# A change to a kernel

A Trainium2 kernel in raw Bass. Each change is traced through the code before it is run; then its result is given, and at the end why.

## The inputs

From the reference program:

~~~python
kernel_name = 'mk_vit_tower_d1_tok_img768_r4_b7b4ca'
~~~

The reference program's inputs, by name, type and shape:

~~~text
x: float32 [16, 3, 96, 96]
L0_tok_W: float32 [192, 768]
L0_tok_b: float32 [192]
L0_attn_w_in: float32 [192, 768]
L0_attn_b_in: float32 [768]
L0_attn_w_filt: float32 [64, 192]
L0_attn_b_filt: float32 [192]
L0_attn_w_short: float32 [192, 1, 3]
L0_attn_b_short: float32 [192]
L0_attn_w_out: float32 [192, 192]
L0_attn_b_out: float32 [192]
L0_ffn_router_w: float32 [192, 8]
L0_ffn_router_b: float32 [8]
L0_ffn_w1: float32 [8, 192, 288]
L0_ffn_b1: float32 [8, 288]
L0_ffn_w2: float32 [8, 288, 192]
L0_ffn_b2: float32 [8, 192]
~~~

## The kernel

This version passes the check below. Parts that the changes do not touch are left out, as marked.

~~~python
import math
import concourse.bass as bass
from concourse import mybir
from contextlib import ExitStack
D = 192
DA, DB = 128, 64
IMAGES, SEQ = 16, 36
TOK = IMAGES * SEQ
TT = [(s, min(128, TOK - s)) for s in range(0, TOK, 128)]
NT = len(TT)
PIX = 768
KP = PIX // 128
PAIRS = IMAGES // 2
PTOK = 2 * SEQ
POINTS = 54
PF = 2 * POINTS
HALF = TOK // 2
HIM = IMAGES // 2
TAPS = 64
E = 8
HID = 288
HC = E * HID // 128
SPREAD_TILES = [(2 * e, 2 * e + 1) for e in range(E)] + [(j,) for j in range(2 * E, HC)]
GATE_COL = [(192, 128), (320, 128), (448, 128), (576, 128), (704, 64)]
P_BZA, P_BZB, P_BV1A, P_BV2A, P_BV2B, P_WSA, P_WSB, P_BSA, P_BSB, P_B1 = 0, 1, 2, 3, 4, 5, 8, 11, 12, 13
NPAR = P_B1 + HC
CHUNKS = [(0, 1), (2, 3, 4)]
EPS = 1e-5
W2_STEPS = {3: 1, 6: 2, 8: 3, 10: 4, 12: 5}
W1_STEP = 4
LN2_STEPS = {1: 2, 2: 3, 4: 4}
ROUTE_STEP = 10
PIECES = 6
W1P = HC * 128 // PIECES
W2P = HC // PIECES
WARM = 9
GE_RING, RING = 5, 6
AHEAD = 5
FOLD = [(HC - 2, HC - 1), (HC - 7, HC - 6, HC - 3)]
ACC_BANK = [(2, 3, 3, 5, 4), (4, 2, 2, 3, 5)]
TR2_BANK = (4, 2, 4, 5, 4)
MERGE_BANK = (2, 3, 2, 3, 4)
TR2_LAG = 5
HIGH_LAG, DOWN_LAG = 2, 5
ROWS128 = dict(ident=128, tokb=D, par=NPAR, iota=E, rb=E, rw=2 * E)
ROWS65 = dict(waug=D, basis=2 * PF)
ROWS108 = dict(fwd=PF, inv=2 * PTOK)
LATE128 = dict(wo_a=D, wo_b=D)
def columns(pack):
    at, found = 0, {}
    for name, width in pack.items():
        found[name] = slice(at, at + width)
        at += width
    return found
def build(nc, xt, tokw, win, binx, rows128, rows65, rows108, late128, b2, w1, w2, c_sel, out):
    f32, f32r, u32 = mybir.dt.float32, mybir.dt.float32r, mybir.dt.uint32
    ALU, ACT, AX = mybir.AluOpType, mybir.ActivationFunctionType, mybir.AxisListType
    ctx = ExitStack()
    with ctx:
        def sb(name, shape, dt=f32):
            return ctx.enter_context(nc.sbuf_tensor(name, shape, dt))
        def sem(name):
            return ctx.enter_context(nc.semaphore(name))
        x_s = sb("x_s", [128, KP * TOK])
        tokw_s = sb("tokw_s", [128, KP, D])
        win_s = sb("win_s", [128, 2, 4 * D])
        win_h = sb("win_h", [128, 2, 4 * D], f32r)
        win_l = sb("win_l", [128, 4 * D], f32r)
        pk128 = sb("pk128", [128, sum(ROWS128.values())])
        pk65 = sb("pk65", [TAPS + 1, sum(ROWS65.values())])
        pk108 = sb("pk108", [PF, sum(ROWS108.values())])
        pkl = sb("pkl", [128, sum(LATE128.values())])
        at = columns(ROWS128)
        ident_s, tokb_s, par_s, iota_s, rb_s = (pk128[:, at[n]] for n in ("ident", "tokb", "par", "iota", "rb"))
        rw_s = pk128[:, at["rw"]].rearrange("p (a e) -> p a e", a=2)
        at = columns(ROWS65)
        waug_s = pk65[:, at["waug"]]
        basis_s = pk65[:, at["basis"]].rearrange("p (a r) -> p a r", a=2)
        at = columns(ROWS108)
        fwd_s = pk108[:PTOK + 1, at["fwd"]]
        inv_s = pk108[:, at["inv"]].rearrange("p (a t) -> p a t", a=2)
        at = columns(LATE128)
        woa_s, wob_s = pkl[:, at["wo_a"]], pkl[:, at["wo_b"]]
        rw_hl = sb("rw_hl", [128, 2, 2, E], f32r)
        stage = sb("stage", [128, PIECES, 2 * W1P])
        w1_h = sb("w1_h", [128, 2, HC * 128], f32r)
        w1_l = sb("w1_l", [128, HC * 128], f32r)
        stage2 = sb("stage2", [128, PIECES, W2P * D])
        w2_hl = sb("w2_hl", [128, HC, 2, D], f32r)
        b2_s = sb("b2_s", [2 * E, D])
        b2_hl = sb("b2_hl", [128, 2, D], f32r)
        sel_r = sb("sel_r", [128, len(SPREAD_TILES) * 128], f32r)
        eps_s = sb("eps_s", [128, 1])
        scrap = sb("scrap", [128, 4])
        minus_half = sb("minus_half", [128, 1])
        euler = sb("euler", [128, E * len(CHUNKS[-1])])
        idle = sb("idle", [128, 512], mybir.dt.bfloat16)
        h_s = sb("h_s", [128, NT, D])
        h2_s = sb("h2_s", [128, NT, D])
        o_s = h_s
        st = [sb(f"st{n}", [128, NT, 6]) for n in range(2)]
        mv = [sb(f"mv{n}", [128, NT, 2]) for n in range(2)]
        sd = [sb(f"sd{n}", [128, NT]) for n in range(2)]
        rs = [sb(f"rs{n}", [128, NT]) for n in range(2)]
        xn = sb("xn", [128, NT, 2 * DA])
        xt32 = sb("xt32", [128, 2, TOK])
        xth = sb("xth", [128, 2, TOK], f32r)
        xtl = sb("xtl", [128, 2, TOK], f32r)
        spec_s = sb("spec_s", [PF, 2, D])
        xp_s = win_s[:PTOK + 1, :, :].rearrange("p a n -> p (a n)").rearrange("p (g d) -> p g d", d=D)
        p_s = [x_s[:PF, n * PAIRS * D:(n + 1) * PAIRS * D].rearrange("p (g d) -> p g d", d=D) for n in range(2)]
        zs_a = sb("zs_a", [DA, 2, HALF])
        zs_b = sb("zs_b", [128, 2, HALF])
        u_a = g_a = zs_a
        u_b = sb("u_b", [DB, 2, HALF])
        g_b = u_b
        xs_a = sb("xs_a", [DA, TOK])
        xs_b = sb("xs_b", [DB, TOK])
        yt_a = y_a = sb("y_a", [DA, TOK])
        yt_b = y_b = sb("y_b", [128, TOK])
        tokw_flat = tokw_s[:, :, :].rearrange("p a d -> p (a d)")
        outer_s = sb("outer_s", [128, 4 * HALF])
        outer = [[[both[:(DA, DB)[k], (2 * k + tap) * HALF:(2 * k + tap + 1) * HALF] for tap in range(2)] for k in range(2)]
                 for both in (tokw_flat, outer_s[:, :])]
        lg = sb("lg", [128, NT, E])
        mx = sb("mx", [128, NT, E])
        ix = sb("ix", [128, NT, E], u32)
        ixf = sb("ixf", [128, NT, 2])
        dl = sb("dl", [128, NT, E])
        ex = sb("ex", [128, NT, E])
        m1 = sb("m1", [128, NT, E])
        m2 = sb("m2", [128, NT, E])
        mk = sb("mk", [128, NT, E])
        em = sb("em", [128, NT, E])
        se = sb("se", [128, NT])
        re = sb("re", [128, NT])
        gt = sb("gt", [128, NT, E])
        ghl = sb("ghl", [128, NT, 2 * E])
        gT = sb("gT", [128, NT * 128], f32r)
        CW = max(sum(TT[t][1] for t in ts) for ts in CHUNKS)
        ge, gm = (x_s[:, n * GE_RING * CW:(n + 1) * GE_RING * CW].rearrange("p (r c) -> p r c", c=CW) for n in range(2))
        gmhl = sb("gmhl", [128, RING, 2 * CW], f32r)
        bank = [ctx.enter_context(nc.psum_tensor(f"bank{i}", [128, 512], f32)) for i in range(8)]
# ... lines 144 to 174 left out
        NS = len(steps)
        spreads = [(c, q) for c in range(len(CHUNKS)) for q in range(len(SPREAD_TILES))]
        def spread_of(i):
            c, j = steps[i]
            return c * len(SPREAD_TILES) + next(q for q, tiles in enumerate(SPREAD_TILES) if j in tiles)
        def chunk_cols(c):
            s = TT[CHUNKS[c][0]][0]
            return s, sum(TT[t][1] for t in CHUNKS[c])
        def piece1(q):
            return stage[:, q, :].rearrange("p (a n) -> p a n", a=2)
        def piece2(q):
            return stage2[:, q, :].rearrange("p (j d) -> p j d", d=D)
        def transposed(b, rows):
            return bank[b][:, :256].rearrange("p (a c) -> p a c", a=2)[:, :, :rows]
        def stacks(t):
            return 2 * TT[t][1] <= 128
        def high_cols(c, t):
            s, n = TT[t]
            at = s - chunk_cols(c)[0]
            return slice(at, at + n)
        def low_cols(c, t):
            w, last = chunk_cols(c)[1], CHUNKS[c][-1]
            if not stacks(last):
                shift = w
            elif t == last:
                shift = TT[last][1]
            else:
                shift = w + TT[last][1]
            at = high_cols(c, t)
            return slice(at.start + shift, at.stop + shift)
        def tile_of(token):
            return token // 128
# ... lines 207 to 209 left out
            def load_x(t, halves=(0, 1)):
                s, n = TT[t]
                c = slice(KP * s + halves[0] * KP // 2 * n, KP * s + (halves[-1] + 1) * KP // 2 * n)
                done = ld_x0_rest if halves == (1,) else ld_x[t]
                sp.dma_start(x_s[:, c], xt[:, c]).then_inc(done, 16)
# ... lines 215 to 247 left out
            def low_w1(q):
                pool.wait_ge(w1_hi, q + 1)
                c = slice(q * W1P, (q + 1) * W1P)
                g.tensor_tensor(w1_l[:, c], piece1(q)[:, 0], w1_h[:, 0, c].bitcast(f32), ALU.subtract).then_inc(w1_lo, 1)
                pool.wait_ge(w1_lo, 2 * q + 1)
                g.tensor_tensor(w1_h[64:128, 1, c], piece1(q)[64:128, 1], w1_h[64:128, 1, c].bitcast(f32),
                                ALU.subtract).then_inc(w1_lo, 1)
                pool.wait_ge(w1_lo, 2 * q + 2)
            def low_w2(q):
                pool.wait_ge(w2_hi, q + 1)
                c = slice(q * W2P, (q + 1) * W2P)
                g.tensor_tensor(w2_hl[:, c, 1, :], piece2(q), w2_hl[:, c, 0, :].bitcast(f32), ALU.subtract).then_inc(w2_lo, 1)
            def small_lows():
                pool.wait_ge(sm_hi, 2)
                g.tensor_tensor(rw_hl[:, 0, 1, :], rw_s[:, 0], rw_hl[:, 0, 0, :].bitcast(f32), ALU.subtract).then_inc(sm_lo, 1)
                pool.wait_ge(sm_lo, 1)
                g.tensor_tensor(rw_hl[64:128, 1, 0, :], rw_s[64:128, 1], rw_hl[64:128, 1, 0, :].bitcast(f32),
                                ALU.subtract).then_inc(sm_lo, 1)
                pool.wait_ge(sm_lo, 2)
                g.tensor_tensor(b2_hl[:2 * E, 1, :], b2_s[:, :], b2_hl[:2 * E, 0, :].bitcast(f32), ALU.subtract).then_inc(sm_lo, 1)
            def inverse_deviation(n, t):
                rows = TT[t][1]
                pool.wait_ge(eps_added[n], 1 if n == 0 else t + 1)
                g.tensor_tensor(rs[n][:rows, t:t + 1], mv[n][:rows, t, 1:2], minus_half[:rows, :], ALU.pow).then_inc(rs_ready[n], 1)
            def exponentials(c):
                ts = CHUNKS[c]
                w = slice(ts[0], ts[-1] + 1)
                pool.wait_ge(dl_ready, c + 1)
                powers_of = euler[:, :len(ts) * E].rearrange("p (t e) -> p t e", e=E)
                g.tensor_tensor(ex[:, w, :], powers_of, dl[:, w, :], ALU.pow).then_inc(exp_done, 1)
# ... lines 278 to 318 left out
        def _(act):
# ... lines 320 to 322 left out
            def cut_high(dst, src, done):
                nc.scalar.activation(dst, src, ACT.Copy).then_inc(done, 1)
            def deviation(t):
                rows = TT[t][1]
                act.wait_ge(var_ready[0], t + 1)
                nc.scalar.activation(sd[0][:rows, t:t + 1], mv[0][:rows, t, 1:2], ACT.Sqrt,
                                     bias=eps_s[:rows, :]).then_inc(sd_ready[0], 1)
            def high_w1(q):
                act.wait_ge(ld_w1[q], 16)
                cut_high(w1_h[:, :, q * W1P:(q + 1) * W1P], piece1(q), w1_hi)
            def high_w2(q):
                act.wait_ge(ld_w2[q], 16)
                cut_high(w2_hl[:, q * W2P:(q + 1) * W2P, 0, :], piece2(q), w2_hi)
            def cut_tile(n, t, done, b):
                s, rows = TT[t]
                act.wait_ge(done, t + 1)
                nc.scalar.activation(xth[:, :, s:s + rows], transposed(b, rows), ACT.Copy).then_inc(hi_ready[n], 1)
            def keep(t, b):
                s, rows = TT[t]
                nc.scalar.activation(xt32[:, :, s:s + rows], transposed(b, rows), ACT.Copy).then_inc(xt_ready, 1)
            tables = [ACT.Sqrt, ACT.Silu, ACT.Gelu]
            def load_table(function):
                nc.scalar.activation(scrap[:, tables.index(function)][:, None], eps_s[:, :], function)
            def filter_spectrum():
                act.wait_ge(spec_mm, 1)
                nc.scalar.activation(spec_s[:, :, :], bank[5][:PF, :2 * D].rearrange("p (a d) -> p a d", a=2),
                                     ACT.Copy).then_inc(spec_ev, 1)
            act.wait_ge(eps_set, 1)
            load_table(ACT.Sqrt)
            deviation(0)
            deviation(1)
            act.wait_ge(ld_win, 16)
            cut_high(win_h[:, 0, :], win_s[:, 0, :], win_hi)
            cut_high(win_h[:, 1, :], win_s[:, 1, :], win_hi)
            deviation(2)
            cut_tile(0, 0, tr_done, 2)
            keep(0, 2)
            cut_tile(0, 1, tr_done, 3)
            keep(1, 3)
            deviation(3)
            high_w1(0)
            cut_tile(0, 2, tr_done, 2)
            keep(2, 2)
            load_table(ACT.Silu)
            filter_spectrum()
            def taps(h):
                act.wait_ge(xt_ready, (3, NT)[h])
                if h == 0:
                    act.wait_ge(tok_done, NT)
                c = slice(h * HALF, (h + 1) * HALF)
                for k, (xs, x, w, bias, rows) in enumerate(((xs_a, xt32[:, 0], P_WSA, P_BSA, DA),
                                                            (xs_b, xt32[:DB, 1], P_WSB, P_BSB, DB))):
                    nc.scalar.activation(xs[:, c], x[:, c], ACT.Identity, bias=par_s[:rows, bias:bias + 1],
                                         scale=par_s[:rows, w + 1:w + 2])
                    nc.scalar.activation(outer[h][k][0], x[:, c], ACT.Copy, scale=par_s[:rows, w:w + 1])
                    nc.scalar.activation(outer[h][k][1], x[:, c], ACT.Copy, scale=par_s[:rows, w + 2:w + 3]).then_inc(xs_mid, 1)
            def project(p):
                act.wait_ge(px_done, p + 1)
                nc.scalar.activation(xp_s[:PTOK, 2 * p:2 * p + 2, :], bank[4][:PTOK, :2 * D].rearrange("p (a d) -> p a d", a=2),
                                     ACT.Copy).then_inc(px_ev, 1)
            def silu_a(h):
                act.wait_ge(gate_mm, 5 * h + 1)
                nc.scalar.activation(zs_a[:, h, :], bank[6 + (5 * h) % 2][:, :HALF], ACT.Silu,
                                     bias=par_s[:, P_BZA:P_BZA + 1]).then_inc(silu_done, 1)
            def silu_b(h):
                act.wait_ge(gate_mm, 5 * h + 2)
                nc.scalar.activation(zs_b[64:128, h, :], bank[6 + (5 * h + 1) % 2][0:64, :HALF], ACT.Silu,
                                     bias=par_s[0:64, P_BZB:P_BZB + 1]).then_inc(silu_done, 1)
            project(0)
            cut_tile(0, 3, tr_done, 3)
            keep(3, 3)
            silu_a(0)
            silu_b(0)
            project(1)
            cut_tile(0, 4, tr_done, 2)
            keep(4, 2)
            taps(0)
            high_w1(1)
            project(2)
            silu_a(1)
            taps(1)
            silu_b(1)
            project(3)
            act.wait_ge(ld_b2, 16)
            act.wait_ge(b2_blank, 1)
            cut_high(rw_hl[:, :, 0, :], rw_s, sm_hi)
            cut_high(b2_hl[:2 * E, 0, :], b2_s[:, :], sm_hi)
            high_w1(2)
            cut_tile(1, 0, tr2_done, TR2_BANK[0])
            cut_tile(1, 1, tr2_done, TR2_BANK[1])
            load_table(ACT.Gelu)
            high_w1(3)
            high_w1(4)
            high_w2(0)
            def gelu(i):
                c, j = steps[i]
                w = chunk_cols(c)[1]
                act.wait_ge(up_done, i + 1)
                if i >= GE_RING:
                    act.wait_ge(gm_done, i - GE_RING + 1)
                nc.scalar.activation(ge[:, i % GE_RING, :w], bank[6 + i % 2][:, :w], ACT.Gelu,
                                     bias=par_s[:, P_B1 + j:P_B1 + j + 1]).then_inc(gelu_done, 1)
            def high(i):
                w = chunk_cols(steps[i][0])[1]
                act.wait_ge(gm_done, i + 1)
                if i >= RING:
                    act.wait_ge(down_done, i - RING + 1)
                nc.scalar.activation(gmhl[:, i % RING, :w], gm[:, i % GE_RING, :w], ACT.Copy).then_inc(gmh_done, 1)
            for i in range(NS + HIGH_LAG):
                if i < NS:
                    gelu(i)
                if i >= HIGH_LAG:
                    high(i - HIGH_LAG)
                if i in W2_STEPS:
                    high_w2(W2_STEPS[i])
                if i == W1_STEP:
                    high_w1(PIECES - 1)
                if i - TR2_LAG in LN2_STEPS:
                    t = LN2_STEPS[i - TR2_LAG]
                    cut_tile(1, t, tr2_done, TR2_BANK[t])
        @block.vector
        def _(dve):
            v = nc.vector
            v.memset(idle[:, :], 0.0).then_inc(idle_set, 1)
            v.memset(y_b[DB:, :], 1.0).then_inc(ones_set, 1)
            def stats(n, tiles, src):
                for t in tiles:
                    rows = TT[t][1]
                    dve.wait_ge((h_ready, h2_ready)[n], t + 1)
                    v.bn_stats(st[n][:rows, t, :], src[:rows, t, :]).then_inc(stat[n], 1)
                for t in tiles:
                    rows = TT[t][1]
                    dve.wait_ge(stat[n], t + 1)
                    v.bn_aggr(mv[n][:rows, t, :], st[n][:rows, t, :]).then_inc(var_ready[n], 1)
                    if n == 1 or t == NT - 1:
                        dve.wait_ge(var_ready[n], t + 1)
                        v.tensor_scalar(mv[n][:rows, t, 1:2], mv[n][:rows, t, 1:2], EPS, None, ALU.add).then_inc(eps_added[n], 1)
            def embed(t):
                rows = TT[t][1]
                dve.wait_ge(tok_done, t + 1)
                v.tensor_tensor(h_s[:rows, t, :], bank[t % 2][:rows, :D], tokb_s[:rows, :], ALU.add).then_inc(h_ready, 1)
                stats(0, (t,), h_s)
            def normalise(n, t, src):
                rows = TT[t][1]
                if n == 0 and t < NT - 1:
                    dve.wait_ge(sd_ready[0], t + 1)
                    v.reciprocal(rs[n][:rows, t:t + 1], sd[n][:rows, t:t + 1]).then_inc(rs_ready[n], 1)
                dve.wait_ge(rs_ready[n], t + 1)
                v.tensor_scalar(xn[:rows, t, :DA], src[:rows, t, :DA], mv[n][:rows, t, 0:1], rs[n][:rows, t:t + 1],
                                ALU.subtract, ALU.mult).then_inc(xn_ready[n], 1)
                v.tensor_scalar(xn[:rows, t, DA:].rearrange("p (a d) -> p a d", a=2),
                                src[:rows, t:t + 1, DA:].broadcast_to([rows, 2, DB]), mv[n][:rows, t, 0:1],
                                rs[n][:rows, t:t + 1], ALU.subtract, ALU.mult).then_inc(xn_ready[n], 1)
            def cut(n, t):
                s, rows = TT[t]
                c = slice(s, s + rows)
                dve.wait_ge(hi_ready[n], t + 1)
                if n == 0:
                    dve.wait_ge(xt_ready, t + 1)
                    src = xt32[:, :, c]
                else:
                    src = transposed(TR2_BANK[t], rows)
                v.tensor_tensor(xtl[:, :, c], src, xth[:, :, c].bitcast(f32), ALU.subtract).then_inc(split[n], 1)
            def low_win():
                dve.wait_ge(win_hi, 2)
                v.tensor_tensor(win_l[:, :], win_s[:, 0, :], win_h[:, 0, :].bitcast(f32), ALU.subtract).then_inc(win_lo, 1)
                v.tensor_tensor(win_h[64:128, 1, :], win_s[64:128, 1, :], win_h[64:128, 1, :].bitcast(f32),
                                ALU.subtract).then_inc(win_lo, 1)
            def spectrum(p, parts=(0, 1)):
                dve.wait_ge(fwd_done, p + 1)
                dve.wait_ge(spec_ev, 1)
                for k in parts:
                    v.tensor_tensor(p_s[k][:, 2 * p:2 * p + 2, :], bank[5][:PF, :2 * D].rearrange("p (a d) -> p a d", a=2),
                                    spec_s[:, k:k + 1, :].broadcast_to([PF, 2, D]), ALU.mult).then_inc(spec_mul, 1)
            def gate_bank(h, m):
                return bank[6 + (5 * h + m) % 2]
            def first_gate_b(h):
                dve.wait_ge(silu_done, 2 * h + 2)
                v.scalar_tensor_tensor(u_b[:, h, :], gate_bank(h, 1)[64:128, :HALF], par_s[64:128, P_BZB:P_BZB + 1],
                                       zs_b[64:128, h, :], ALU.add, ALU.mult).then_inc(gate_done, 1)
            def first_gate_a(h):
                dve.wait_ge(gate_mm, 5 * h + 3)
                v.scalar_tensor_tensor(u_a[:, h, :], gate_bank(h, 2)[:, :HALF], par_s[:, P_BV1A:P_BV1A + 1],
                                       zs_a[:, h, :], ALU.add, ALU.mult).then_inc(gate_done, 1)
            def second_gate_a(h):
                dve.wait_ge(gate_mm, 5 * h + 4)
                dve.wait_ge(gate_done, 4 * h + 2)
                v.scalar_tensor_tensor(g_a[:, h, :], gate_bank(h, 3)[:, :HALF], par_s[:, P_BV2A:P_BV2A + 1],
                                       u_a[:, h, :], ALU.add, ALU.mult).then_inc(gate_done, 1)
            def second_gate_b(h):
                dve.wait_ge(gate_mm, 5 * h + 5)
                v.scalar_tensor_tensor(g_b[:, h, :], gate_bank(h, 4)[0:DB, :HALF], par_s[0:DB, P_BV2B:P_BV2B + 1],
                                       u_b[:, h, :], ALU.add, ALU.mult).then_inc(gate_done, 1)
            def mix(h, k):
                c = slice(h * HALF, (h + 1) * HALF)
                y, g, r = ((y_a, g_a, DA), (y_b, g_b, DB))[k]
                dve.wait_ge(inv_done[k], h + 1)
                dve.wait_ge(gate_done, 4 * h + 3 + k)
                v.tensor_tensor(y[:r, c], bank[k][:r, :HALF], g[:, h, :], ALU.mult).then_inc(y_done[k], 1)
            def add_short(h, k):
                c = slice(h * HALF, (h + 1) * HALF)
                yt, y, xs, r = ((yt_a, y_a, xs_a, DA), (yt_b, y_b, xs_b, DB))[k]
                dve.wait_ge(y_done[k], h + 1)
                dve.wait_ge(xs_step, 4 * h + 3 + k)
                v.tensor_tensor(yt[:r, c], y[:r, c], xs[:, c], ALU.add).then_inc(yt_done, 1)
            def residual(t):
                rows = TT[t][1]
                dve.wait_ge(wo_done, t + 1)
                v.tensor_tensor(h2_s[:rows, t, :], bank[MERGE_BANK[t]][:rows, :D], h_s[:rows, t, :],
                                ALU.add).then_inc(h2_ready, 1)
            def logits(c):
                ts = CHUNKS[c]
                n, w = len(ts), slice(ts[0], ts[-1] + 1)
                dve.wait_ge(lg_set, 1)
                dve.wait_ge(rt_done, c + 1)
                groups = ((128, ts),) if c == 0 else ((128, ts[:-1]), (TT[-1][1], ts[-1:]))
                for part in range(2):
                    for k, (rows, tiles) in enumerate(groups):
                        g, m = slice(tiles[0], tiles[-1] + 1), len(tiles)
                        src = bank[5][:rows, :2 * E * NT].rearrange("p (t a e) -> p t a e", a=2, e=E)[:, g, part]
                        other = lg[:rows, g, :] if part else rb_s[:rows, None, :].broadcast_to([rows, m, E])
                        if part:
                            dve.wait_ge(lg_ev[c], k + 1)
                        v.tensor_tensor(lg[:rows, g, :], src, other, ALU.add).then_inc(lg_ev[c], 1)
                dve.wait_ge(lg_ev[c], 2 * len(groups))
                for t in ts:
                    v.max(mx[:, t, :], lg[:, t, :]).then_inc(mx_ready, 1)
                dve.wait_ge(mx_ready, ts[-1] + 1)
                v.tensor_tensor(dl[:, w, :], lg[:, w, :], mx[:, w, 0:1].broadcast_to([128, n, E]), ALU.subtract).then_inc(dl_ready, 1)
                for t in ts:
                    last = v.max_index(ix[:, t, :], mx[:, t, :], lg[:, t, :])
                last.then_inc(ix_ready, 1)
                dve.wait_ge(ix_ready, 2 * c + 1)
                v.tensor_copy(ixf[:, w, :], ix[:, w, 0:2]).then_inc(ix_ready, 1)
                dve.wait_ge(ix_ready, 2 * c + 2)
                iota = iota_s[:, None, :].broadcast_to([128, n, E])
                v.tensor_tensor(m1[:, w, :], iota, ixf[:, w, 0:1].broadcast_to([128, n, E]), ALU.is_equal).then_inc(best, 1)
                v.tensor_tensor(m2[:, w, :], iota, ixf[:, w, 1:2].broadcast_to([128, n, E]), ALU.is_equal).then_inc(best, 1)
                dve.wait_ge(best, 4 * c + 2)
                v.tensor_tensor(mk[:, w, :], m1[:, w, :], m2[:, w, :], ALU.add).then_inc(best, 1)
            def gate_values(c):
                ts = CHUNKS[c]
                n, w = len(ts), slice(ts[0], ts[-1] + 1)
                dve.wait_ge(exp_done, c + 1)
                v.reduce_sum(se[:, w], ex[:, w, :], axis=AX.X).then_inc(sum_ready, 1)
                dve.wait_ge(best, 4 * c + 3)
                v.tensor_tensor(em[:, w, :], ex[:, w, :], mk[:, w, :], ALU.mult).then_inc(best, 1)
                dve.wait_ge(sum_ready, 2 * c + 1)
                v.reciprocal(re[:, w], se[:, w]).then_inc(sum_ready, 1)
                dve.wait_ge(best, 4 * c + 4)
                dve.wait_ge(sum_ready, 2 * c + 2)
                v.tensor_tensor(gt[:, w, :], em[:, w, :], re[:, w, None].broadcast_to([128, n, E]), ALU.mult).then_inc(ghl_ready, 1)
                dve.wait_ge(ghl_ready, 3 * c + 1)
                v.tensor_copy(ghl[:, w, 0:E].bitcast(f32r), gt[:, w, :]).then_inc(ghl_ready, 1)
                dve.wait_ge(ghl_ready, 3 * c + 2)
                v.tensor_tensor(ghl[:, w, E:2 * E], gt[:, w, :], ghl[:, w, 0:E], ALU.subtract).then_inc(ghl_ready, 1)
            def gates_down(c):
                s, cols = chunk_cols(c)
                dve.wait_ge(no_gates_set, 1)
                dve.wait_ge(gtr_done, c + 1)
                v.tensor_copy(gT[:2 * E, s:s + cols], bank[5][:2 * E, :cols]).then_inc(gT_ready, 1)
            def weigh(i):
                w = chunk_cols(steps[i][0])[1]
                dve.wait_ge(gelu_done, i + 1)
                dve.wait_ge(gb_done, spread_of(i) + 1)
                v.tensor_tensor(gm[:, i % GE_RING, :w], bank[(spread_of(i) + 1) % 2][:, :w], ge[:, i % GE_RING, :w],
                                ALU.mult).then_inc(gm_done, 1)
            def low(i):
                c = steps[i][0]
                ts = CHUNKS[c]
                dve.wait_ge(gmh_done, i + 1)
                for run in ((ts[:-1], ts[-1:]) if stacks(ts[-1]) else (ts,)):
                    src = slice(high_cols(c, run[0]).start, high_cols(c, run[-1]).stop)
                    dst = slice(low_cols(c, run[0]).start, low_cols(c, run[-1]).stop)
                    last = v.tensor_tensor(gmhl[:, i % RING, dst], gm[:, i % GE_RING, src],
                                           gmhl[:, i % RING, src].bitcast(f32), ALU.subtract)
                last.then_inc(gml_done, 1)
            def fold(c, k):
                t = CHUNKS[c][k]
                rows = TT[t][1]
                dve.wait_ge(down_done, c * HC + FOLD[c][k])
                b = bank[ACC_BANK[0][t]]
                for part in (1, 0):
                    if stacks(t):
                        src = b[part * rows:(part + 1) * rows, :D]
                    else:
                        src = b[:rows, part * D:(part + 1) * D]
                    v.tensor_tensor(h2_s[:rows, t, :], src, h2_s[:rows, t, :], ALU.add).then_inc(folded, 1)
                    dve.wait_ge(folded, 2 * t + 2 - part)
            def finish(c):
                for k, t in enumerate(CHUNKS[c]):
                    rows = TT[t][1]
                    if k < len(CHUNKS[c]) - 1:
                        dve.wait_ge(acc_done, t + 1 - c)
                    else:
                        dve.wait_ge(down_done, (c + 1) * HC)
                    v.tensor_tensor(o_s[:rows, t, :], bank[ACC_BANK[1][t]][:rows, :D], h2_s[:rows, t, :],
                                    ALU.add).then_inc(fin_done, 1)
            dve.wait_ge(ld_128, 16)
            embed(0)
            normalise(0, 0, h_s)
            embed(1)
            normalise(0, 1, h_s)
            embed(2)
            normalise(0, 2, h_s)
            low_win()
            cut(0, 0)
            embed(3)
            normalise(0, 3, h_s)
            cut(0, 1)
            embed(4)
            cut(0, 2)
            normalise(0, 4, h_s)
            cut(0, 3)
            first_gate_b(0)
            spectrum(0)
            first_gate_a(0)
            second_gate_a(0)
            cut(0, 4)
            spectrum(1)
            second_gate_b(0)
            mix(0, 0)
            add_short(0, 0)
            mix(0, 1)
            add_short(0, 1)
            spectrum(2)
            first_gate_b(1)
            residual(0)
            stats(1, (0,), h2_s)
            spectrum(3, (0,))
            residual(1)
            stats(1, (1,), h2_s)
            spectrum(3, (1,))
            normalise(1, 0, h2_s)
            normalise(1, 1, h2_s)
            first_gate_a(1)
            cut(1, 0)
            cut(1, 1)
            second_gate_a(1)
            second_gate_b(1)
            logits(0)
            gate_values(0)
            mix(1, 1)
            gates_down(0)
            mix(1, 0)
            add_short(1, 1)
            add_short(1, 0)
            for i in range(NS + 1):
                if i - TR2_LAG in LN2_STEPS:
                    cut(1, LN2_STEPS[i - TR2_LAG])
                if i < NS:
                    weigh(i)
                if i == ROUTE_STEP + 7:
                    gates_down(1)
                for c in range(len(CHUNKS)):
                    for k in range(len(CHUNKS[c])):
                        if i == c * HC + FOLD[c][k] + DOWN_LAG - 2:
                            fold(c, k)
                if i == HC + DOWN_LAG - 2:
                    finish(0)
                if i >= 1:
                    low(i - 1)
                if i == 1:
                    residual(2)
                    residual(3)
                    residual(4)
                if i in LN2_STEPS:
                    stats(1, (LN2_STEPS[i],), h2_s)
                if i - 1 in LN2_STEPS:
                    normalise(1, LN2_STEPS[i - 1], h2_s)
                if i == ROUTE_STEP:
                    logits(1)
                if i == ROUTE_STEP + 5:
                    gate_values(1)
            finish(1)
        @block.tensor
        def _(pe):
            mm = nc.tensor.matmul
            def five(dst, rows, cols, n, w_h, w_l, x_side, start=True, stop=True):
                terms = ((xth[:, 0], w_h[:, 0]), (xth[:, 0], w_l), (xtl[:, 0], w_h[:, 0]),
                         (xth[:, 1], w_h[:, 1]), (xtl[:, 1], w_h[:, 1]))
                for k, (x, w) in enumerate(terms):
                    a, b = x[:, rows], w[:, cols]
                    if x_side == "moving":
                        a, b = b, a
                    last = mm(dst, a, b, start=start and k == 0, stop=stop and k == len(terms) - 1)
                return last
            pe.wait_ge(idle_set, 1)
            for _ in range(WARM):
                mm(bank[7][:, :], idle[:, :128], idle[:, :], start=True, stop=True)
            def filter_spectrum():
                pe.wait_ge(ld_65, 16)
                for k in range(2):
                    last = mm(bank[5][:PF, k * D:(k + 1) * D], basis_s[:, k, :], waug_s, start=True, stop=True)
                last.then_inc(spec_mm, 1)
            def embed(t):
                s, n = TT[t]
                pe.wait_ge(ld_x[t], 16)
                if t == 0:
                    pe.wait_ge(ld_tokw, 16)
                if t >= 2:
                    pe.wait_ge(h_ready, t - 1)
                for k in range(KP):
                    if t == 0 and k == KP // 2:
                        pe.wait_ge(ld_x0_rest, 16)
                        pe.wait_ge(ld_tokw_rest, 16)
                    last = mm(bank[t % 2][:n, :D], x_s[:, KP * s + k * n:KP * s + (k + 1) * n], tokw_s[:, k, :],
                              start=k == 0, stop=k == KP - 1)
                last.then_inc(tok_done, 1)
            def transpose(n, t, b, done):
                rows = TT[t][1]
                pe.wait_ge(xn_ready[n], 2 * t + 2)
                if n == 0 and t >= 2:
                    pe.wait_ge(xt_ready, t - 1)
                if n == 1 and t == 0:
                    pe.wait_ge(px_ev, 4)
                if n == 1 and t == 1:
                    pe.wait_ge(h2_ready, 2)
                if n == 1 and t == 3:
                    pe.wait_ge(gT_ready, 1)
                if n == 1 and t >= 2:
                    pe.wait_ge(split[1], t - 1)
                dst = transposed(b, rows)
                nc.tensor.transpose(dst[:, 0], xn[:rows, t, 0:DA], ident_s[:rows, :rows])
                nc.tensor.transpose(dst[:, 1], xn[:rows, t, DA:], ident_s[:rows, :rows]).then_inc(done, 1)
            def project(p):
                pe.wait_ge(split[0], tile_of((2 * p + 2) * PTOK - 1) + 1)
                if p == 0:
                    pe.wait_ge(win_lo, 2)
                else:
                    pe.wait_ge(px_ev, p)
                for q in range(2):
                    g = 2 * p + q
                    last = five(bank[4][:PTOK, q * D:(q + 1) * D], slice(g * PTOK, (g + 1) * PTOK), slice(0, D), 0,
                                win_h, win_l, "stationary")
                last.then_inc(px_done, 1)
            def forward(p):
                pe.wait_ge(px_ev, p + 1)
                if p == 0:
                    pe.wait_ge(ld_binx, 16)
                    pe.wait_ge(ld_108, 16)
                    pe.wait_ge(spec_ev, 1)
                else:
                    pe.wait_ge(spec_mul, 2 * p)
                mm(bank[5][:PF, :2 * D], fwd_s, xp_s[:, 2 * p:2 * p + 2, :], start=True, stop=True).then_inc(fwd_done, 1)
            def gate(h, m):
                i = 5 * h + m
                if m == 0:
# ... lines 771 to 795 left out
            def merge(t):
                s, n = TT[t]
                pe.wait_ge(yt_done, 2 * ((s + n - 1) // HALF + 1))
                if t == 2:
                    pe.wait_ge(split[1], 2)
                if t < 2:
                    pe.wait_ge(xt_ready, NT)
                    pe.wait_ge(ld_late, 16)
                    pe.wait_ge(ones_set, 1)
                elif t < 4:
                    pe.wait_ge(h2_ready, t - 1)
                b = bank[MERGE_BANK[t]][:n, :D]
                mm(b, yt_a[:, s:s + n], woa_s, start=True, stop=False)
                mm(b, yt_b[:, s:s + n], wob_s, start=False, stop=True).then_inc(wo_done, 1)
            def logits(c):
                if c == 0:
                    pe.wait_ge(sm_lo, 3)
                    pe.wait_ge(spec_mul, 8)
                pe.wait_ge(split[1], CHUNKS[c][-1] + 1)
                for t in CHUNKS[c]:
                    s, n = TT[t]
                    dst = bank[5][:n, 2 * t * E:2 * (t + 1) * E]
                    mm(dst, xth[:, 0, s:s + n], rw_hl[:, 0, :, :], start=True, stop=False)
                    mm(dst[:, :E], xtl[:, 0, s:s + n], rw_hl[:, 0, 0, :], start=False, stop=False)
                    mm(dst[:, :E], xth[:, 1, s:s + n], rw_hl[:, 1, 0, :], start=False, stop=False)
                    last = mm(dst[:, :E], xtl[:, 1, s:s + n], rw_hl[:, 1, 0, :], start=False, stop=True)
                last.then_inc(rt_done, 1)
            def gates_across(c):
                pe.wait_ge(ghl_ready, 3 * c + 3)
                s0 = chunk_cols(c)[0]
                for t in CHUNKS[c]:
                    s, n = TT[t]
                    last = nc.tensor.transpose(bank[5][:2 * E, s - s0:s - s0 + n], ghl[:n, t, :], ident_s[:n, :n])
                last.then_inc(gtr_done, 1)
            def up(i):
                c, j = steps[i]
                s, w = chunk_cols(c)
                if i == 0:
                    pe.wait_ge(gate_done, 8)
                if i >= 2:
                    pe.wait_ge(gelu_done, i - 1)
                if c == 0 and j % 3 == 0:
                    pe.wait_ge(w1_lo, 2 * (j // 3 + 1))
                five(bank[6 + i % 2][:, :w], slice(s, s + w), slice(j * 128, (j + 1) * 128), 1, w1_h, w1_l,
                     "moving").then_inc(up_done, 1)
            def spread(i):
                n = spread_of(i)
                if i > 0 and spread_of(i - 1) == n:
                    return
                c, q = spreads[n]
                s, w = chunk_cols(c)
                if n == 0:
                    pe.wait_ge(ld_sel, 16)
                if n < 2:
                    pe.wait_ge(y_done[(n + 1) % 2], 2)
                else:
                    c0, q0 = spreads[n - 2]
                    pe.wait_ge(gm_done, c0 * HC + SPREAD_TILES[q0][-1] + 1)
                if q == 0:
                    pe.wait_ge(gT_ready, c + 1)
                mm(bank[(n + 1) % 2][:, :w], sel_r[:, q * 128:(q + 1) * 128], gT[:, s:s + w], start=True,
                   stop=True).then_inc(gb_done, 1)
            def down(i):
                c, j = steps[i]
                pe.wait_ge(gmh_done, i + 1)
                pe.wait_ge(gml_done, i + 1)
                if c == 0 and j % 3 == 0:
                    pe.wait_ge(w2_lo, j // 3 + 1)
                r = i % RING
                for k, t in enumerate(CHUNKS[c]):
                    s, n = TT[t]
                    if j == 0 and t < 2:
                        pe.wait_ge(h2_ready, NT)
                    elif j == 0 and t == 2:
                        pe.wait_ge(folded, 4)
                    elif j == 0 and t == 3:
                        pe.wait_ge(gT_ready, 2)
                    elif j == 0 and t == 4:
                        pe.wait_ge(fin_done, 1)
                    if j == FOLD[c][k] and t == 0:
                        pe.wait_ge(split[1], NT)
                    elif j == FOLD[c][k] and t == 2:
                        pe.wait_ge(fin_done, 2)
                    elif j == FOLD[c][k]:
                        pe.wait_ge(folded, 2 * t)
                    b = bank[ACC_BANK[j >= FOLD[c][k]][t]]
                    acc, both = b[:n, :D], b[:n, :2 * D]
                    high, low = (gmhl[:, r, cols(c, t)] for cols in (high_cols, low_cols))
                    if j == 0 and stacks(t):
                        pe.wait_ge(no_gates_set, 1)
                        mm(b[:2 * n, :D], gT[:, s:s + 2 * n], b2_hl[:, 0, :], start=True, stop=False)
                        mm(acc, gT[:, s:s + n], b2_hl[:, 1, :], start=False, stop=False)
                    elif j == 0:
                        mm(both, gT[:, s:s + n], b2_hl[:, :, :], start=True, stop=False)
                    if j < FOLD[c][k] and stacks(t):
                        mm(acc, high, w2_hl[:, j, 1, :], start=False, stop=False)
                        last = mm(b[:2 * n, :D], gmhl[:, r, high_cols(c, t).start:low_cols(c, t).stop], w2_hl[:, j, 0, :],
                                  start=False, stop=j == FOLD[c][k] - 1)
                        continue
                    if j < FOLD[c][k]:
                        mm(both, high, w2_hl[:, j, :, :], start=False, stop=False)
                    else:
                        mm(acc, high, w2_hl[:, j, 0, :], start=j == FOLD[c][k], stop=False)
                        mm(acc, high, w2_hl[:, j, 1, :], start=False, stop=False)
                    last = mm(acc, low, w2_hl[:, j, 0, :], start=False, stop=j in (FOLD[c][k] - 1, HC - 1))
                    if j == HC - 1 and k < len(CHUNKS[c]) - 1:
                        last.then_inc(acc_done, 1)
                last.then_inc(down_done, 1)
            embed(0)
            embed(1)
            embed(2)
            pe.wait_ge(ld_128, 16)
            transpose(0, 0, 2, tr_done)
            embed(3)
            transpose(0, 1, 3, tr_done)
            embed(4)
            transpose(0, 2, 2, tr_done)
            filter_spectrum()
            project(0)
            transpose(0, 3, 3, tr_done)
            gate(0, 0)
            gate(0, 1)
            project(1)
            transpose(0, 4, 2, tr_done)
            forward(0)
            gate(0, 2)
            gate(0, 3)
            forward(1)
            gate(0, 4)
            project(2)
            gate(1, 0)
            inverse(0, 0)
            inverse(0, 1)
            forward(2)
            gate(1, 1)
            project(3)
            merge(0)
            forward(3)
            merge(1)
            gate(1, 2)
            gate(1, 3)
            inverse(1, 1, range(0, 2))
            transpose(1, 0, TR2_BANK[0], tr2_done)
            inverse(1, 1, range(2, 3))
            transpose(1, 1, TR2_BANK[1], tr2_done)
            inverse(1, 1, range(3, 4))
            gate(1, 4)
            inverse(1, 0, range(0, 1))
            logits(0)
            inverse(1, 0, range(1, PAIRS // 2))
            for i in range(NS + DOWN_LAG):
                if i < NS:
                    up(i)
                if i == AHEAD - 1:
                    gates_across(0)
                    for first in range(AHEAD - 1):
                        spread(first)
                if AHEAD <= i < NS - 1:
                    spread(i - 1)
                if i == AHEAD - 1:
                    merge(2)
                    merge(3)
                    merge(4)
                if i >= DOWN_LAG:
                    down(i - DOWN_LAG)
                if i in (NS - 1, NS):
                    spread(i - 1)
                if i - TR2_LAG in LN2_STEPS:
                    t = LN2_STEPS[i - TR2_LAG]
                    transpose(1, t, TR2_BANK[t], tr2_done)
                if i == ROUTE_STEP + 2:
                    logits(1)
                if i == ROUTE_STEP + 8:
                    gates_across(1)
def hidden_order():
    import numpy as np
    units = np.arange(E * HID).reshape(E, HID)
    whole = HID // 128 * 128
    return np.concatenate([units[:, :whole].reshape(-1), units[:, whole:].reshape(-1)])
def constants():
    import numpy as np
    k = np.arange(SEQ)
    f_cos, f_sin = np.arange(POINTS // 2 + 1), np.arange(1, POINTS // 2)
    turn = 2 * np.pi / POINTS
    trig = np.concatenate([np.cos(turn * np.outer(f_cos, k)), np.sin(turn * np.outer(f_sin, k))])
    pos = np.sin(np.outer(k, np.arange(TAPS)) / TAPS)
    pos = np.concatenate([pos, np.ones((SEQ, 1))], 1)
    f_all = np.concatenate([f_cos, f_sin])
    basis = np.stack([np.cos(turn * np.outer(f_all, k)) @ pos, np.sin(turn * np.outer(f_all, k)) @ pos])
    basis = np.concatenate([basis, basis], 1).transpose(2, 0, 1)
    fwd = np.zeros((PTOK + 1, PF))
    inv = np.zeros((PF, 2, PTOK))
    theta = turn * np.outer(f_all, k - SEQ // 2)
    weight = np.where((f_all == 0) | (f_all == POINTS // 2), 1.0, 2.0)[:, None] / POINTS
    is_cos = (np.arange(POINTS) < len(f_cos))[:, None]
    first = weight * np.where(is_cos, np.cos(theta), np.sin(theta))
    second = weight * np.where(is_cos, -np.sin(theta), np.cos(theta))
    for b in range(2):
        rows, cols = slice(b * SEQ, (b + 1) * SEQ), slice(b * POINTS, (b + 1) * POINTS)
        fwd[rows, cols] = trig.T
        inv[cols, 0, rows] = first
        inv[cols, 1, rows] = second
    fwd[PTOK] = fwd.sum(0)
    expert = hidden_order() // HID
    expert = np.concatenate([expert[tiles[0] * 128:(tiles[0] + 1) * 128] for tiles in SPREAD_TILES])
    sel = np.tile((np.arange(E)[:, None] == expert[None, :]), (2, 1))
    made = dict(basis=basis.reshape(TAPS + 1, -1), fwd=fwd, inv=inv.reshape(PF, -1), ident=np.eye(128),
                iota=np.tile(np.arange(E), (128, 1)), sel=sel)
    return {n: np.ascontiguousarray(a, dtype=np.float32) for n, a in made.items()}
def kernel(x, L0_tok_W, L0_tok_b, L0_attn_w_in, L0_attn_b_in, L0_attn_w_filt, L0_attn_b_filt,
           L0_attn_w_short, L0_attn_b_short, L0_attn_w_out, L0_attn_b_out, L0_ffn_router_w,
           L0_ffn_router_b, L0_ffn_w1, L0_ffn_b1, L0_ffn_w2, L0_ffn_b2):
    import numpy as np
    import concourse.bacc as bacc
    from concourse.bass_utils import run_bass_kernel_spmd
    def split_rows(w, twice):
        return w[:DA], np.concatenate([w[DA:], w[DA:]]) if twice else w[DA:]
    a = {k: np.asarray(v) for k, v in locals().items() if k == "x" or k.startswith("L0_")}
    patches = a["x"].reshape(IMAGES, 3, 6, 16, 6, 16).transpose(1, 3, 5, 0, 2, 4).reshape(KP, 128, TOK)
    xt = np.concatenate([patches[:, :, s:s + n].transpose(1, 0, 2).reshape(128, KP * n) for s, n in TT], 1)
    order = np.concatenate([np.arange(0, D), D + np.arange(DA), D + np.arange(DA, D), 2 * D + np.arange(DA, D),
                            2 * D + np.arange(DA), 3 * D + np.arange(DA), 3 * D + np.arange(DA, D)])
    win_a, win_b = split_rows(a["L0_attn_w_in"][:, order], True)
    b_in, w_short, b_short = a["L0_attn_b_in"], a["L0_attn_w_short"][:, 0, :], a["L0_attn_b_short"]
    par = np.zeros((128, NPAR), np.float32)
    par[:, P_BZA] = b_in[D:D + DA]
    par[:, P_BZB] = np.concatenate([b_in[D + DA:2 * D], b_in[2 * D + DA:3 * D]])
    par[:, P_BV1A] = b_in[2 * D:2 * D + DA]
    par[:, P_BV2A] = b_in[3 * D:3 * D + DA]
    par[:DB, P_BV2B] = b_in[3 * D + DA:]
    par[:, P_WSA:P_WSA + 3] = w_short[:DA]
    par[:DB, P_WSB:P_WSB + 3] = w_short[DA:]
    par[:, P_BSA] = b_short[:DA]
    par[:DB, P_BSB] = b_short[DA:]
    hidden = hidden_order()
    par[:, P_B1:] = a["L0_ffn_b1"].reshape(-1)[hidden].reshape(HC, 128).T
    wo_a, wo_b = split_rows(a["L0_attn_w_out"], False)
    wo_b = np.concatenate([wo_b, a["L0_attn_b_out"][None]])
    rw_a, rw_b = split_rows(a["L0_ffn_router_w"], True)
    w1 = np.stack(split_rows(a["L0_ffn_w1"].transpose(1, 0, 2).reshape(D, HC * 128)[:, hidden], True), 1)
    w1 = w1.reshape(128, 2, PIECES, W1P).transpose(0, 2, 1, 3).reshape(128, PIECES, 2 * W1P)
    const = constants()
    def pack(rows, layout, **parts):
        assert {n: p.shape[1] for n, p in parts.items()} == layout, (rows, layout)
        return np.concatenate([np.pad(p, ((0, rows - len(p)), (0, 0))) for p in parts.values()], 1)
    def all_rows(row):
        return np.tile(row, (128, 1))
    arrays = dict(
        xt=xt, tokw=a["L0_tok_W"].T.reshape(KP, 128, D).transpose(1, 0, 2), win=np.stack([win_a, win_b], 1), binx=b_in[:D],
        rows128=pack(128, ROWS128, ident=const["ident"], tokb=all_rows(a["L0_tok_b"]), par=par, iota=const["iota"],
                     rb=all_rows(a["L0_ffn_router_b"]), rw=np.concatenate([rw_a, rw_b], 1)),
        rows65=pack(TAPS + 1, ROWS65, waug=np.concatenate([a["L0_attn_w_filt"], a["L0_attn_b_filt"][None]]),
                    basis=const["basis"]),
        rows108=pack(PF, ROWS108, fwd=const["fwd"], inv=const["inv"]),
        late128=pack(128, LATE128, wo_a=wo_a, wo_b=wo_b),
        b2=np.concatenate([a["L0_ffn_b2"]] * 2), w1=w1,
        w2=a["L0_ffn_w2"].reshape(HC * 128, D)[hidden].reshape(HC, 128, D).transpose(1, 0, 2).reshape(128, PIECES, W2P * D),
        c_sel=const["sel"])
    arrays = {k: np.ascontiguousarray(v) for k, v in arrays.items()}
    nc = bacc.Bacc("TRN2", target_bir_lowering=False, num_devices=1)
    args = [nc.dram_tensor(k, v.shape, mybir.dt.from_np(v.dtype), kind="ExternalInput").ap() for k, v in arrays.items()]
    out = nc.dram_tensor("out", (TOK, D), mybir.dt.float32, kind="ExternalOutput").ap()
    build(nc, *args, out)
    r = run_bass_kernel_spmd(nc, [arrays], core_ids=[0])
    return r.results[0]["out"].reshape(IMAGES, SEQ, D)
~~~

## The check

Each version is built for the chip and then run in the instruction-level simulator with its race detector on. The run must end, and the outputs must be finite and agree with the reference within bounds. A version can fail by a data race, a semaphore race, a deadlock, NaN or inf, wrong values, a read of memory that it has not written, or a refusal by the build. The simulator fills memory that was never written with NaN and refuses most reads of bytes that still belong to an earlier tile. The race detector takes semaphore waits and drains, with what follows from them, as order. Queue order serves between TensorE's matmuls and transposes, except in the row-tile case below; on another engine it does not order a compute instruction's write after an earlier compute instruction's read, whatever the distance. It also counts as data races, when nothing orders them, two engines on one PSUM bank and 32-partition quadrant, reads included; two matmuls from different row tiles of one tiling mode into one bank and quadrant; and two Pool instructions in which different Q7 cores both read or both write the same 16 partitions, the cores being counted from each operand's start partition. A wait on an engine's compute instruction covers its earlier compute instructions. Most reads of SBUF or PSUM bytes last written under another tensor's name are refused, padding included.

## Change 1, to the kernel above

~~~diff
--- before.py
+++ after.py
@@ -35,7 +35,7 @@
 W2P = HC // PIECES
 WARM = 9
 GE_RING, RING = 5, 6
-AHEAD = 5
+AHEAD = 6
 FOLD = [(HC - 2, HC - 1), (HC - 7, HC - 6, HC - 3)]
 ACC_BANK = [(2, 3, 3, 5, 4), (4, 2, 2, 3, 5)]
 TR2_BANK = (4, 2, 4, 5, 4)
@@ -661,12 +661,12 @@
             second_gate_a(1)
             second_gate_b(1)
             logits(0)
-            gate_values(0)
             mix(1, 1)
-            gates_down(0)
             mix(1, 0)
             add_short(1, 1)
             add_short(1, 0)
+            gate_values(0)
+            gates_down(0)
             for i in range(NS + 1):
                 if i - TR2_LAG in LN2_STEPS:
                     cut(1, LN2_STEPS[i - TR2_LAG])
@@ -946,16 +946,18 @@
             for i in range(NS + DOWN_LAG):
                 if i < NS:
                     up(i)
-                if i == AHEAD - 1:
-                    gates_across(0)
-                    for first in range(AHEAD - 1):
-                        spread(first)
-                if AHEAD <= i < NS - 1:
-                    spread(i - 1)
-                if i == AHEAD - 1:
+                if i == 2:
                     merge(2)
                     merge(3)
                     merge(4)
+                if i == AHEAD - 1:
+                    gates_across(0)
+                    spread(0)
+                    spread(2)
+                if i == AHEAD:
+                    spread(4)
+                if AHEAD < i < NS - 1:
+                    spread(i - 1)
                 if i >= DOWN_LAG:
                     down(i - DOWN_LAG)
                 if i in (NS - 1, NS):
~~~

### Trace

1. Hunks, in order.
 - `AHEAD` goes from 5 to 6; it sets the tensor trip that issues `gates_across(0)` and the first spreads.
 - On the vector queue, `gate_values(0)` and `gates_down(0)` move behind `mix(1, 1)`, `mix(1, 0)` and both `add_short(1, ·)`. This touches ghl, gT, bank 5, banks 0 and 1, and the counters ghl_ready, gT_ready, y_done and yt_done.
 - On the tensor queue, merges 2, 3 and 4 move to trip 2 (banks 2, 3, 4; wo_done). Spreads 0 and 2 go to trip 5, spread 4 to trip 6, and `spread(i - 1)` runs from trip 7 (banks 0, 1; gb_done).

2. Spread indices. HC = 8·288/128 = 18, and `SPREAD_TILES` is (0,1), (2,3), ..., (14,15), (16,), (17,). Spreads 0, 2, 4 are numbers 0, 1, 2. The old `spread(1)`, `spread(3)` and `spread(5)` returned early, so is any number lost? Trip 7 issues `spread(6)`, number 3, so 0, 1, 2, 3 are consecutive. No number is dropped. The definition of `steps` is in an omitted part, but the `down` and `fold` counts fit chunk 0's 18 tiles first.

3. Vector move. `mix(1, k)` waits for inv_done and gate_done; `add_short` waits for y_done and xs_step. None of these waits needs gT or ghl at the printed lines. On the tensor queue `transpose(1, 3, ...)` waits for gT_ready 1, but it comes at trip 7. The inverse calls precede the loop on the tensor queue; their body is left out. Bank 5 holds logits until `logits(0)` on the vector engine has read it, and `gates_across(0)` waits for `ghl_ready` 3, which follows that read. The move holds.

4. Merges at trip 2. `merge(2)` covers tokens 256 to 383 and waits `yt_done` 2·(383//288+1) = 4, reached by the moved `add_short(1, 0)`. Could bank 2 still be read by `cut(1, 1)`? `pe.wait_ge(split[1], 2)` closes that, and covers bank 4's `cut(1, 0)` for merge 4; h2_ready 1 and 2 cover residuals 0 and 1 in banks 2 and 3. The scalar readers of banks 4 and 2 are behind hi_ready, which those cuts awaited. The queue does not block here, since `add_short(1, 0)` needs nothing from the loop.

5. Scalar loop, first trips. The body is `gelu(i)`, then for i >= HIGH_LAG = 2, `high(i - HIGH_LAG)`.
 - Trip 0: gelu(0), gelu_done 1.
 - Trip 1: gelu(1), gelu_done 2.
 - Trip 2: gelu(2), gelu_done 3; then high(0), `act.wait_ge(gm_done, 1)`.
 - Trip 3: gelu(3), which would bring gelu_done to 4, stands behind high(0)'s wait.

6. Who raises gm_done to 1? Only `weigh(0)`, on the vector queue, which waits `gelu_done` 1 and `dve.wait_ge(gb_done, spread_of(i) + 1)`, that is gb_done >= 1. Only `spread` increments gb_done, through `.then_inc(gb_done, 1)` on its matmul.

7. Tensor loop. `up(i)` for i >= 2 has `pe.wait_ge(gelu_done, i - 1)`.
 - up(2) needs 1, up(3) needs 2, up(4) needs 3: all available before high(0) is released.
 - Trip 4 formerly went on to the spreads, with gelu_done at 3. Now `i == AHEAD - 1` is false at 4, and `down` needs i >= 5, so the trip ends.
 - Trip 5 begins with up(5), which needs gelu_done >= 4. `spread(0)` stands after it in the same queue.

8. Can anything break the ring? up(5) waits for gelu(3); gelu(3) is behind high(0); high(0) waits for weigh(0); weigh(0) waits for spread(0); spread(0) is behind up(5). Each wait is reached in its own engine's program order, and an unmet wait holds the instructions after it. The five-slot `ge` ring would have allowed gelu(3) and gelu(4), since its guard starts at i = 5, but high(0)'s wait comes sooner. No other printed line increments gelu_done, gm_done or gb_done. The ring therefore closes on every schedule.

9. Later places. `spread(4)` at trip 6 would wait for gm_done 2, and `down(0)` at trip 5 for gmh_done 1; neither is reached. Residuals 2 to 4 on the vector queue come after weigh(1), so they also stay waiting.

10. Weighing. The vector move and the early merges show no fault at the printed waits. The delay of the first spread past up(5) gives a circular wait across tensor, scalar and vector engines, independent of timing and of the omitted bodies. No data or semaphore race was found before that point. The forecast is a run that stops with tensor at up(5), scalar at high(0) and vector at weigh(0).

Verdict before the run: it deadlocks (chance of passing: 2 in 100).

### Result

The version deadlocked.

~~~text
DeadlockException: Deadlock detected!
simulate(): machine quiescent with 31 timeline(s) still parked — deadlock:
  core 0 I-1322: parked on SemWait { wait: SyncWait { sync_type: semaphore, id: 201, ant_name: Some("gelu_done"), wait_mode: sem_ge_imm, wait_value: Some(4), wait_reg: None }, receive_overhead_ns: 29 }
  core 0 I-149: parked on SemWait { wait: SyncWait { sync_type: semaphore, id: 164, ant_name: Some("eps_added2"), wait_mode: sem_ge_imm, wait_value: Some(3), wait_reg: None }, receive_overhead_ns: 35 }
[cut]
~~~

## Trying a fix

Step 8 found this ring: I-1322 waits for gelu_done 4, the wait of up(5) under `AHEAD = 6`. The eps_added2 wait for 3 fits step 9's held residuals; the rest is cut. `spread(0)` must precede up(5), so only AHEAD returns to 5.

~~~diff
--- before.py
+++ after.py
@@ -36,5 +36,5 @@
 WARM = 9
 GE_RING, RING = 5, 6
-AHEAD = 6
+AHEAD = 5
 FOLD = [(HC - 2, HC - 1), (HC - 7, HC - 6, HC - 3)]
 ACC_BANK = [(2, 3, 3, 5, 4), (4, 2, 2, 3, 5)]
~~~

Trip 4 issues `spread(0)` and `spread(2)` after up(4), which needs gelu_done 3, available before high(0). Then weigh(0) frees high(0), and gelu(3) frees up(5). Trip 5 issues `spread(4)`; trip 7 issues `spread(6)`, so no number is lost. The early merges and later gates_down(0) stay and keep their own waits. The remaining risk is a race or lost indirect order that the deadlock hid; it looks small. Chance of passing: 93 in 100.

The patched version passed the check.

The run confirms that the patched version ends with outputs in bounds; it was not run on a chip. The patch cures the deadlock but gives up the later first spreads: tensor trips 4 to 7 issue them as before the change. The vector move and the early merges stay. "`spread(0)` must precede up(5)" is too strong: issuing `gelu(3)` ahead of `high(0)` in the scalar loop would also bring gelu_done to 4.

## Why change 1 failed

The deciding rule is that each queue stays at an unmet wait, as the parked instructions in the message show. Before the change the spreads followed `up(4)`, whose count the scalar queue supplies before it stands at `high(0)`. A chip would hang too, since the Trainium skill on debugging hangs names an unsatisfiable set of semaphore waits as a cause; not run there.

The trace in hindsight. The forecast of a deadlock was right. Steps 5 to 7 decided it.

Step 10 is false in "vector at weigh(0)": the vector queue stops earlier, at `gates_down(0)`, on `dve.wait_ge(gtr_done, c + 1)` = 1, because `gates_across(0)` is also behind `up(5)`. Step 8 is false in "Each wait is reached": the gb_done wait of `weigh(0)` is never reached. The ring closes one link sooner, through gtr_done: `weigh(0)` stands behind `gates_down(0)`, and "Step 8 found this ring" in the try holds only for the other links.

The patched version keeps the vector move and the early merges, which settles for the checker the doubts of steps 3 and 4 with the first spreads back at trip 4. Step 3 rested partly on the left-out inverse body, and step 2 on the left-out `steps`.

To carry over. When a producer is moved later behind another wait in its queue, write down the count that wait needs and check that the engine supplying it can reach that count before it waits, directly or through another engine, on the moved producer. Check also the waits that stand before a loop.
